# A change to a kernel

A Trainium2 kernel in raw Bass. Each change is traced through the code before it is run; then its result is given, and at the end why.

## The inputs

From the reference program:

~~~python
kernel_name = 'mk_adaln_d1_jaxref_r4_b06c38'
~~~

The reference program's inputs, by name, type and shape:

~~~text
L0_attn_x: float32 [1, 2048, 512]
L0_attn_w_qkv: float32 [512, 1536]
L0_attn_b_qkv: float32 [1536]
L0_attn_w_out: float32 [512, 512]
L0_attn_b_out: float32 [512]
L0_ffn_gate_up_packed: int32 [2816, 64]
L0_ffn_gate_up_scales: float16 [4, 2816]
L0_ffn_down_packed: int32 [512, 176]
L0_ffn_down_scales: float16 [11, 512]
L0_c: float32 [1, 512]
L0_wmod: float32 [512, 3072]
~~~

## The kernel

This version passes the check below. Parts that the changes do not touch are left out, as marked.

~~~python
from contextlib import ExitStack
import concourse.bass as bass
from concourse import mybir
P = 128
S, D, H = 2048, 512, 16
HD = D // H
KT = D // P
C = 512
TC = C // P
NC = S // C
ST = S // P
HG = P // HD
NG = H // HG
NI = 1408
IT = NI // P
GU = 2 * NI
WG = 16
NIB = 8
DN = IT * D // NG
PC = GU + DN
# ... lines 21 to 27 left out
F16, BF16, I32 = mybir.dt.float16, mybir.dt.bfloat16, mybir.dt.int32
# ... lines 29 to 31 left out
def phase_a(nc, io, keep):
    QK = 2 * KT
    QS = 4
    with ExitStack() as ctx:
        def sb(name, shape, dt=F32):
            return ctx.enter_context(nc.sbuf_tensor(name, shape, dt))
        def sem(name):
            return ctx.enter_context(nc.semaphore(name))
# ... lines 40 to 56 left out
        h_hi = sb("h_hi_a", [P, 2, KT, C], F32R)
        h_lo = sb("h_lo_a", [P, 2, KT, C], F32R)
# ... lines 59 to 102 left out
        def _(sp):
            for started in (*qk_out, *v_out):
                sp.sem_inc(started, 1)
            def load_x(i):
                sp.dma_start(xs[:, :, :], io["x"][bass.ds(i * C, C), :]
                             .rearrange("(t p) d -> p t d", p=P)).then_inc(x_loaded, 16)
            for t in range(TC):
                sp.dma_start(xs[:, t, :], io["x"][t * P:(t + 1) * P, :]).then_inc(x0_loaded[t], 16)
# ... lines 111 to 152 left out
        def _(act):
            act.sem_inc(qk_evac, 2)
            act.sem_inc(ht_done, 1)
            act.dma_start(c_row[:, :], io["c"].partition_broadcast(P)).then_inc(small_loaded, 16)
            act.dma_start(bias_qk[:, :], io["bias_qk"]).then_inc(small_loaded, 16)
            act.dma_start(bias_v[:, :], io["bias_v"].partition_broadcast(P)).then_inc(small_loaded, 16)
# ... lines 159 to 188 left out
            def chunk(i, more):
                for n in range(QK):
# ... lines 191 to 197 left out
                    nc.scalar.activation(qf[:, n % 2, :], qk_ps[n % 2][:, :], ACT.Identity,
                                         bias=bias_qk[:, n:n + 1],
                                         scale=HD ** -0.5 if n < KT else 1.0).then_inc(qk_evac, 1)
# ... lines 201 to 209 left out
        def _(dve):
            dve.sem_inc(v_evac, 2)
            dve.sem_inc(h_lo_done, 1)
            dve.sem_inc(qk_lo_done, 1)
            def statistics(i, t):
# ... lines 215 to 220 left out
                dve.sem_inc(stats_seen, 1)
                nc.vector.bn_aggr(mv[:, t, :], stats[:, t, :]).then_inc(mv_done, 1)
            def normalize(i):
                dve.wait_ge(sd_done, i + 1)
                nc.vector.reciprocal(rstd[:, 1, :], rstd[:, 0, :]).then_inc(rstd_done, 1)
                dve.wait_ge(rstd_done, i + 1)
                dve.wait_ge(tp_done, i * KT + 1)
                for t in range(TC):
                    nc.vector.tensor_scalar(xn[:, t, :], xs[:, t, :], mv[:, t, 0:1], rstd[:, 1, t:t + 1],
                                            ALU.subtract, ALU.mult).then_inc(xn_done, 1)
            def split_h(i, tiles=range(KT)):
# ... lines 232 to 234 left out
                for f in tiles:
                    dve.wait_ge(ht_done, i * KT + f + 2)
                    nc.vector.tensor_copy(h_hi[:, i % 2, f, :], ht[:, f, :]).then_inc(h_hi_done, 1)
# ... lines 238 to 245 left out
            def modulation(n):
                m = MOD_ORDER[n]
                dve.wait_ge(mod_loaded[n % 2], 16 * (n // 2) + 16)
                for f in range(KT):
# ... lines 250 to 252 left out
                    last = nc.vector.scalar_tensor_tensor(
                        out=mod_junk[:, :], in0=mod_w[:, n % 2, f, :], scalar=1.0, in1=c_row[:, :],
                        op0=ALU.mult, op1=ALU.mult, accum_out=mods[:, m, f:f + 1]).then_inc(clamp_step, 1)
# ... lines 256 to 273 left out
                else:
                    nc.vector.tensor_scalar(mods[:, m, :], mods[:, m, :], 1.0, None, ALU.mult).then_inc(mod_done, 1)
# ... lines 276 to 318 left out
        def _(pe):
            pe.sem_inc(tp_done, 1)
            pe.sem_inc(qk_ready, 1)
            pe.sem_inc(v_ready, 1)
# ... lines 323 to 330 left out
            def project(i, kind, n):
# ... lines 332 to 337 left out
                for f in range(KT):
                    if (kind, n) == UNITS[0]:
                        pe.wait_ge(h_lo_done, i * KT + f + 2)
                    if kind == "qk":
                        cols = slice(n * P, (n + 1) * P)
                        parts = [(w_hi[:, f, cols], h_hi[:, i % 2, f, :]), (w_lo[:, f, cols], h_hi[:, i % 2, f, :]),
                                 (w_hi[:, f, cols], h_lo[:, i % 2, f, :])]
                        out = qk_ps[n % 2]
                    else:
                        rows = slice(n * P, (n + 1) * P)
                        wv = slice(2 * D, 3 * D)
                        parts = [(h_hi[:, i % 2, f, rows], w_hi[:, f, wv]), (h_hi[:, i % 2, f, rows], w_lo[:, f, wv]),
# ... lines 350 to 364 left out
def attention_and_feed_forward(nc, io, keep):
    BR, XR, PR = 3, 3, 3
    STRIPS = [slice(n * HD, (n + 1) * HD) for n in range(P // HD)]
    ROWM = 3 * HD
    PIECES = 6
    PW = PC // PIECES
    DOWN_PIECES = DN // PW
    STEPS = [TC * (c + 1) for c in range(NC)]
    NSTEP = sum(STEPS)
    ROUND = [(g, c, k) for g in range(NG) for c in range(NC) for k in range(STEPS[c])]
    START = {(g, c): ROUND.index((g, c, 0)) for g in range(NG) for c in range(NC)}
    LAST = NG - 1
    def units(g, c):
        return [(g, c, t, j, b) for t in range(TC) for j in range(HG) for b in range(c + 1)]
    UNIT = [x for g in range(NG) for c in range(NC) for x in units(g, c)]
    AHEAD = 44
    PLAN = [[] for _ in ROUND]
    ROWS_AT = [[] for _ in ROUND]
    for g in range(NG):
        todo = [x for x in UNIT[AHEAD:] if x[0] == g]
        first, end = (0, START[0, 3] - 3) if g == 0 else (START[g - 1, 3] - 2, START[g, 3] - 2)
        for n, x in enumerate(todo):
            at = first + n * (end - first) // len(todo)
            PLAN[at].append(x)
            if x[2:] == (TC - 1, HG - 1, x[1]):
                ROWS_AT[at + 1].append(x[:2])
                assert at + 1 < START[x[:2]]
    ROW_ORDER = [(0, 0)] + [x for at in ROWS_AT for x in at]
    assert UNIT[len(units(0, 0)) - 1] == units(0, 0)[-1]
    PIECE_ORDER = [(2 * u + s, p) for u in range(NG // 2)
# ... lines 395 to 397 left out
    PIECES_AT = [[] for _ in ROUND]
    for n in range(NPIECE // 2):
        PIECES_AT[START[0, 3] + 5 * n if n < 8 else START[1, 3] + 4 * (n - 8)].append(n)
        PIECES_AT[START[2, 0] + 2 + 7 * n // 2].append(NPIECE // 2 + n)
    GATES_AT = START[1, 0]
    WO_AT = {START[LAST, 1] + 2 * k: k for k in range(KT)}
    BIAS_AT = START[LAST, 2] + 2
    SPLIT_AT = {START[LAST, 3] - 1: 0, START[LAST, 3]: 1}
    FRONT_AT = {START[LAST, 3] + 1 + 3 * t: t for t in range(TC)}
# ... lines 407 to 412 stand in the diff
        return (t + 1) * P if b == c else C
    LAG = 2
# ... lines 415 to 427 left out
    with ExitStack() as ctx:
        def sb(name, offset, shape, dt=F32):
            return nc.alloc_sbuf_tensor_at(name, shape, dt, offset=HOME + offset)
        def sem(name):
            return ctx.enter_context(nc.semaphore(name))
        q_st = [sb("q_st0", 0, [P, HG, S], F16), sb("q_st1", 69632, [P, HG, S], F16)]
        k_st = [sb("k_st0", 187008, [P, HG, S], F16), sb("k_st1", 86016, [P, HG, S], F16)]
        v_g = [sb("v_g0", 16384, [P, ST, P]), sb("v_g1", 102400, [P, ST, P])]
        w_gu_all = sb("w_gu", 24576, [P, KT * GU], F16)
        w_dn_all = sb("w_dn", 47104, [P, IT * D], F32R)
        prob = sb("prob", 110592, [P, PR, HG, C])
# ... lines 439 to 449 stand in the diff
        row_max = sb("row_max", 209792, [P, TC * HG])
        max16 = sb("max16", 209856, [P, TC * HG], F16)
        ones = sb("ones", 209888, [P, HD])
        shift = sb("shift", 210016, [P, 1], I32)
        full_scale = sb("full_scale", 210048, [P, 1], F16)
        sc16 = sb("sc16", 210080, [P, GU // P * KT], F16)
        sc = sb("sc", 210272, [P, GU // P * KT])
        eps = sb("eps_c", 210624, [P, 2])
        stats = sb("stats_c", 210656, [P, TC, 6])
        mv = sb("mv_c", 210752, [P, TC, 2])
# ... lines 460 to 465 stand in the diff
        xy = sb("xy", 16384, [P, KT, C])
# ... lines 467 to 474 stand in the diff
        h1 = sb("h1", 108544, [P, 2, C])
        h1_hi = sb("h1_hi", 112640, [P, HB, C], F32R)
# ... lines 477 to 482 left out
        def banks(*names):
            with ExitStack() as stack:
                return [stack.enter_context(nc.psum_tensor(name, [P, C], F32)) for name in names]
# ... lines 486 to 492 left out
        q_loaded = [sem(f"q_loaded{s}") for s in range(2)]
        k_loaded = [sem(f"k_loaded{s}") for s in range(2)]
        v_loaded = [sem(f"v_loaded{s}") for s in range(2)]
        packed_loaded = [sem(f"packed_loaded{n}") for n in range(2)]
        shift_loaded = sem("shift_loaded")
        wo_loaded = sem("wo_loaded")
        wo_split = sem("wo_split")
# ... lines 500 to 510 left out
        sc_ready = sem("sc_ready")
        rows_read = sem("rows_read")
        prob_ready = sem("prob_ready")
# ... lines 514 to 526 stand in the diff
        decoded = sem("decoded")
        scales_loaded = sem("scales_loaded")
        b_loaded = sem("b_loaded")
# ... lines 530 to 541 left out
        x1_done = sem("x1_done")
# ... lines 543 to 585 left out
        def _(sp):
            sp.dma_start(shift[:, :], io["shifts"]).then_inc(shift_loaded, 16)
            for cols, loaded in ((slice(0, C), first_loaded[0]), (slice(C, 2 * C), first_loaded[1]),
                                 (slice(2 * C, S), rest_loaded)):
                for stack, tile, parts in ((k_st[0], KT, (0, 1, 0)), (q_st[0], 0, (0, 0, 1))):
                    for n, part in enumerate(parts):
                        sp.dma_start(stack[n * HD:(n + 1) * HD, :, cols],
                                     io["qk_parts"][tile, part].rearrange("(j d) s -> d j s", j=HG)[:, :, cols])\
                          .then_inc(loaded, 16)
                if loaded is first_loaded[1]:
                    for s in range(2):
                        sp.dma_start(k_st[s][ROWM:ROWM + 1, :, :], io["minus_unit"]).then_inc(units_loaded, 16)
            sp.dma_start(v_g[0][:, :, :], io["v_rows"][:, 0:P].rearrange("(t p) d -> p t d", p=P))\
              .then_inc(v_loaded[0], 16)
            sp.dma_start(io["gate_row"].rearrange("g (f p) -> p g f", p=P), keep["gates"][:, :, :],
                         allow_slow_non_contiguous=True).then_inc(gates_sent, 16)
            sp.dma_start(gab[:, :], io["b_out"].partition_broadcast(P)).then_inc(b_loaded, 16)
            sp.dma_start(sc16[:, :], io["scales"]).then_inc(scales_loaded, 16)
# ... lines 604 to 627 stand in the diff
            def load_x(i):
                sp.dma_start(x1_rows(i, 0, TC), io["x"][bass.ds(i * C, C), :]
                             .rearrange("(t p) d -> p t d", p=P)).then_inc(x_loaded, 16)
            def tail(i, last=False):
                for t in range(TC):
# ... lines 633 to 636 left out
                    sp.dma_start(io["out"][bass.ds(i * C + t * P, P), :], ht[:, t, :]).then_inc(out_sent, 16)
            def chunk(i, first, last):
                if not last:
                    sp.wait_ge(tp_done, i * KT + KT)
                    sp.wait_ge(y_loaded, i * 16 + 16)
                    sp.sem_inc(xy_free, 1)
                    load_y(i + 1)
                if not first:
                    tail(i - 1)
                if not last:
                    sp.wait_ge(x_loaded, i * 16 + 16)
                    sp.sem_inc(x_free, 1)
                    load_x(i + 1)
# ... lines 650 to 661 stand in the diff
            tail(NC - 1, True)
# ... lines 663 to 669 stand in the diff
            nc.gpsimd.memset(eps[:, 0:1], EPS).then_inc(consts_c, 1)
            nc.gpsimd.memset(eps[:, 1:2], RMS_EPS).then_inc(consts_c, 1)
            nc.gpsimd.memset(full_scale[:, :], 2.0 ** 14).then_inc(full_scale_set, 1)
            pool.wait_ge(full_scale_set, 1)
            def values(n):
                return code[:, n % 2, :].bitcast(F16).rearrange("p (w h) -> p w h", h=2)[:, :, 1]
            def down_count(n):
                return n // (2 * PIECES) * (2 * DOWN_PIECES) + n % (2 * PIECES)
            def unpack(n):
                g, p = PIECE_ORDER[n]
                pool.wait_ge(masked, n + 1)
                nc.gpsimd.tensor_tensor(w_gu_all[:, g * GU + p * PW:g * GU + (p + 1) * PW], values(n),
                                        full_scale[:, :].to_broadcast([P, PW]), ALU.mult).then_inc(decoded, 1)
            def unpack_down(n):
                g, p = PIECE_ORDER[n]
                at = g * DN + p * PW - GU
                d = down_count(n)
                pool.wait_ge(scale_loaded, 16 * d + 16)
                pool.wait_ge(masked, n + 1)
                nc.gpsimd.tensor_tensor(down_val[:, :], values(n), down_scale[:, :], ALU.mult).then_inc(decoded, 1)
                pool.wait_ge(decoded, n + 3)
                if d + 1 < NG * DOWN_PIECES:
                    load_scale(d + 1)
                high = w_dn_all[:, at:at + PW]
                nc.gpsimd.tensor_copy(high, down_val[:, :]).then_inc(down_hi_done, 1)
# ... lines 695 to 697 left out
                nc.gpsimd.tensor_tensor(down_lo[:, :], down_val[:, :], high.bitcast(F32),
                                        ALU.subtract).then_inc(down_lo_done, 1)
                pool.wait_ge(down_lo_done, d + 2)
                pool.dma_start(io["w_dn_lo"][:, at:at + PW], down_lo[:, :]).then_inc(down_out, 16)
            def load_scale(d):
# ... lines 703 to 720 stand in the diff
                    pool.wait_ge(gates_loaded, 16)
                nc.gpsimd.tensor_tensor(wo_stage[:, k, :], wo_stage[:, k, :], gate_rows[:, 0, :], ALU.mult)\
                  .then_inc(wo_split, 1)
                pool.wait_ge(wo_split, 3 * k + 1)
                nc.gpsimd.tensor_copy(wo_hi[:, k, :], wo_stage[:, k, :]).then_inc(wo_split, 1)
                pool.wait_ge(wo_split, 3 * k + 2)
                nc.gpsimd.tensor_tensor(wo_lo[:, k, :], wo_stage[:, k, :], wo_hi[:, k, :].bitcast(F32),
                                        ALU.subtract).then_inc(wo_split, 1)
# ... lines 729 to 734 left out
            def hidden(i, o):
                pool.wait_ge(silu_done, i * IT + o + 1)
                pool.wait_ge(d_read, i * ND + DB + d_place(o, 1, KT - 1) + 1)
                nc.gpsimd.tensor_tensor(h1[:, o % 2, :], h1[:, o % 2, :], gu[:, o % 2, 1, :], ALU.mult)\
# ... lines 739 to 742 left out
                                        ALU.subtract).then_inc(h1_lo_done, 1)
            def finish(i, tiles=range(TC)):
# ... lines 745 to 750 stand in the diff
                        hidden(i, o - 1)
                        low(i, o - 1)
                    if not first and o == 3:
                        finish(i - 1)
# ... lines 755 to 767 stand in the diff
                        load_piece(n + 2)
                    if n % (2 * PIECES) < 2 * DOWN_PIECES:
# ... lines 770 to 776 left out
            pool.wait_ge(step_done, NG * NSTEP + NSTEP + PR)
            pool.wait_ge(down_out, 16 * NG * DOWN_PIECES)
            for (a, b), loaded in zip(LO_PARTS, lo_loaded):
                pool.dma_start(w_dn_lo[:, a:b, :], io["w_dn_lo"].rearrange("p (t o) -> p t o", t=IT)[:, a:b, :])\
                  .then_inc(loaded, 16)
# ... lines 782 to 787 left out
        def _(act):
            act.sem_inc(prob_ready, 1)
            act.sem_inc(y_copied, 1)
            act.sem_inc(sums_copied, 1)
            act.sem_inc(a_read, 1)
            entry = [0]
            def rows(g, c):
                act.wait_ge(sc_ready, entry[0] + 1)
                for j in range(HG):
                    nc.scalar.copy(q_st[g % 2][ROWM:ROWM + 1, j, c * C:(c + 1) * C],
                                   sc_ps[entry[0] % BR][j * HD:j * HD + 1, :]).then_inc(rows_read, 1)
                entry[0] += 1
            def exponentials(at, g, c, k):
                for j in range(HG):
                    act.wait_ge(sc_ready, entry[0] + 1)
                    if j == 0:
                        act.wait_ge(step_done, at + NSTEP + 1)
                    nc.scalar.activation(prob[:, at % PR, j, lo(c, k):C], sc_ps[entry[0] % BR][:, lo(c, k):C],
                                         ACT.Exp).then_inc(prob_ready, 1)
                    entry[0] += 1
# ... lines 808 to 816 stand in the diff
                nc.scalar.activation(rstd[:, 0, :], mv[:, :, 1], ACT.Sqrt, bias=eps[:, 0:1]).then_inc(sd_done, 1)
            def modulate(i, f):
# ... lines 819 to 855 left out
            def chunk(i, first, last):
                if not first:
# ... lines 858 to 860 left out
                for o in range(IT + 1):
# ... lines 862 to 873 left out
                    if (o, 1) in TAIL_AT and not first:
# ... lines 875 to 877 left out
                    if (o, 1) in TP_AT and not last:
                        if TP_AT[o, 1] == 0 and not first:
# ... lines 880 to 886 left out
            for at, (g, c, k) in enumerate(ROUND):
                exponentials(at, g, c, k)
                if k == 0 and at:
                    copy_out(*ROUND[at - 1][:2])
# ... lines 891 to 895 left out
            copy_out(LAST, NC - 1)
# ... lines 897 to 910 left out
                                     scale=DOWN_SCALE ** 2 / D).then_inc(rms_done, 1)
        @block.vector
# ... lines 913 to 920 stand in the diff
            dve.wait_ge(shift_loaded, 16)
# ... lines 922 to 933 stand in the diff
                for g, c, t, j, b in todo:
                    n = unit[0]
                    dve.wait_ge(mx_ready, n + 1)
                    nc.vector.reduce_max(max_part[:, t * HG + j, b:b + 1], mx_ps[n % XR][:, 0:bank_width(c, t, b)], X)\
                      .then_inc(mx_free, 1)
                    unit[0] += 1
                    if (t, j, b) == (TC - 1, HG - 1, c):
                        dve.wait_ge(mx_free, n + 1 + MX0 + XR)
                        nc.vector.reduce_max(row_max[:, :], max_part[:, :, 0:c + 1], X).then_inc(row_max_done, 1)
                        chunks[0] += 1
# ... lines 944 to 960 stand in the diff
                dve.wait_ge(scales_loaded, 16)
                nc.vector.tensor_tensor(gab[:, :], gab[:, :], gate_rows[:, 0, :], ALU.mult).then_inc(gab_done, 1)
                nc.vector.tensor_scalar(gate_rows[:, 1, :], gate_rows[:, 1, :], DOWN_SCALE, None, ALU.mult)\
                  .then_inc(gate_scaled, 1)
                nc.vector.tensor_copy(sc[:, :], sc16[:, :]).then_inc(scaled, 1)
            def split_y(i, t):
# ... lines 967 to 969 left out
                cols = slice(t * P, (t + 1) * P)
                nc.vector.tensor_copy(y_hi[:, t % 2, :, :], xy[:, :, cols]).then_inc(y_hi_done, 1)
                dve.wait_ge(y_hi_done, i * TC + t + 1)
                nc.vector.tensor_tensor(y_lo[:, t % 2, :, :], xy[:, :, cols], y_hi[:, t % 2, :, :].bitcast(F32),
                                        ALU.subtract).then_inc(y_lo_done, 1)
            def residual(i, t):
                dve.wait_ge(prod_ready, i * TC + t + 2)
                dve.wait_ge(bias_added, i * TC + t + 1)
                nc.vector.tensor_tensor(row_tile(i, t), row_tile(i, t), front_bank(i, t)[:, :], ALU.add)\
                  .then_inc(x1_done, 1)
            def statistics(i, t):
                dve.wait_ge(x1_done, i * TC + t + 2)
                dve.sem_inc(rows_seen, 1)
                nc.vector.bn_stats(stats[:, t, :], row_tile(i, t)).then_inc(stats_done, 1)
                dve.wait_ge(stats_done, i * TC + t + 1)
                dve.sem_inc(rows_seen, 1)
                nc.vector.bn_aggr(mv[:, t, :], stats[:, t, :]).then_inc(mv_done, 1)
            def normalize(i):
                dve.wait_ge(sd_done, i + 1)
                nc.vector.reciprocal(rstd[:, 1, :], rstd[:, 0, :]).then_inc(rstd_done, 1)
                dve.wait_ge(rstd_done, i + 1)
                dve.wait_ge(y_lo_done, i * TC + TC)
                for t in range(TC):
                    nc.vector.tensor_scalar(xy[:, t, :], row_tile(i, t), mv[:, t, 0:1], rstd[:, 1, t:t + 1],
                                            ALU.subtract, ALU.mult).then_inc(xn_done, 1)
            def split_h(i):
                for f in range(KT):
                    dve.wait_ge(ht_done, i * KT + f + 1)
                    nc.vector.tensor_copy(h_hi[:, f, :], ht[:, f, :]).then_inc(h_hi_done, 1)
                    dve.wait_ge(h_hi_done, i * KT + f + 1)
                    nc.vector.tensor_tensor(h_lo[:, f, :], ht[:, f, :], h_hi[:, f, :],
                                            ALU.subtract).then_inc(h_lo_done, 1)
            def add_group(i, o, s, k):
# ... lines 1003 to 1008 left out
                nc.vector.scalar_tensor_tensor(out=gu[:, o % 2, s, :], in0=d_ps[n % DB][:, :],
                                               scalar=sc_gu[:, s * IT + o, k:k + 1], in1=gu[:, o % 2, s, :],
                                               op0=ALU.mult, op1=ALU.add).then_inc(d_read, 1)
# ... lines 1012 to 1015 left out
            def tail_norm(i, tiles):
                if 0 in tiles:
                    dve.wait_ge(rms_done, i + 1)
                    nc.vector.reciprocal(rms[:, 1, :], rms[:, 0, :]).then_inc(rms_inv, 1)
                    dve.wait_ge(rms_inv, i + 1)
                for t in tiles:
                    nc.vector.scalar_tensor_tensor(out=ht[:, t, :], in0=ht[:, t, :], scalar=rms[:, 1, t:t + 1],
                                                   in1=gate_rows[:, 1, :], op0=ALU.mult, op1=ALU.mult)\
                      .then_inc(normed, 1)
            def hidden_last(i, o):
                dve.wait_ge(silu_done, i * IT + o + 1)
                dve.wait_ge(d_read, i * ND + DB + d_place(o, 1, KT - 1) + 1)
                nc.vector.tensor_tensor(h1[:, o % 2, :], h1[:, o % 2, :], gu[:, o % 2, 1, :], ALU.mult)\
# ... lines 1029 to 1032 left out
            def rows_last(i):
                dve.wait_ge(out_sent, i * (16 * TC))
                for t in range(TC):
                    dve.wait_ge(rms_done, i + t + 1)
                    nc.vector.reciprocal(rms[:, 1, t:t + 1], rms[:, 0, t:t + 1]).then_inc(rms_inv, 1)
                    dve.wait_ge(rms_inv, i + t + 1)
                    nc.vector.scalar_tensor_tensor(out=ht[:, t, :], in0=acc_ps[t][:, :], scalar=rms[:, 1, t:t + 1],
                                                   in1=gate_rows[:, 1, :], op0=ALU.mult, op1=ALU.mult)\
# ... lines 1041 to 1044 left out
            def chunk(i, first, last):
                if not first:
                    acc_out(i - 1)
                for o in range(IT):
                    for k in range(1, KT):
                        for s in range(2):
                            add_group(i, o, s, k)
                        if not first and (o, k) == (3, 1):
                            tail_norm(i - 1, (2, 3))
                        if not last:
                            place = o * (KT - 1) + k - 1
                            for (tile, slot), t in PROD_AT.items():
# ... lines 1057 to 1061 left out
                                if after == 2 and t + 2 < TC:
                                    split_y(i + 1, t + 2)
                            if o == 3 and k < KT - 1:
# ... lines 1065 to 1072 stand in the diff
                    split_h(i + 1)
            maxima(UNIT[:AHEAD])
            for at in range(len(ROUND)):
# ... lines 1076 to 1078 left out
                if at in SPLIT_AT:
                    split_y(0, SPLIT_AT[at])
                for part in range(KT):
# ... lines 1082 to 1089 stand in the diff
                    t = FRONT_AT[at]
                    if t + 2 < TC:
                        split_y(0, t + 2)
# ... lines 1093 to 1104 left out
        def _(pe):
            pe.sem_inc(step_done, NSTEP + PR)
            pe.sem_inc(prod_ready, 1)
            unit, exps, copies = [0], [0], [0]
            readers = []
            def unit_scores(x):
# ... lines 1111 to 1116 left out
                for m, strip in enumerate(STRIPS):
                    last = nc.tensor.matmul(mx_ps[bank][strip, 0:w], q_st[s][0:ROWM, j, q0 + m * HD:q0 + (m + 1) * HD],
                                            k_st[s][0:ROWM, j, b * C:b * C + w], start=True, stop=(b < c),
                                            tile_position=(0, m * HD))
                if b == c:
                    for m, strip in enumerate(STRIPS):
                        last = nc.tensor.matmul(mx_ps[bank][strip, w - P:w], keep["identb"][:, strip],
                                                keep["mask_qk"][:, :], start=False, stop=True, tile_position=(0, m * HD))
# ... lines 1125 to 1129 left out
            def maxima(todo):
                for x in todo:
# ... lines 1132 to 1134 left out
                    if g and x[1:] == (0, 0, 0, 0):
                        pe.wait_ge(q_loaded[g % 2], 48 * ((g - 1) // 2 + 1))
                        pe.wait_ge(k_loaded[g % 2], 48 * ((g - 1) // 2 + 1))
# ... lines 1138 to 1150 left out
            def scores(g, c, k, heads):
                a, s = lo(c, k), g % 2
                for j in heads:
                    bank = sc_ps[len(readers) % BR]
                    wait_free()
                    if k == 0 and j == 0:
                        pe.wait_ge(rows_read, HG * (ROW_ORDER.index((g, c)) + 1))
# ... lines 1158 to 1170 left out
            def values_product(at):
                g, c, k = ROUND[at]
                a = lo(c, k)
                pe.wait_ge(prob_ready, HG * at + HG + 1)
                if k == c == 0:
                    pe.wait_ge(v_loaded[g % 2], g // 2 * 16 + 16)
                if k == 0:
                    pe.wait_ge(y_copied, g * NC + c + 1)
# ... lines 1179 to 1182 left out
            def sums(at):
                g, c, k = ROUND[at]
                a = lo(c, k)
                if k == 0:
                    pe.wait_ge(sums_copied, g * NC + c + 1)
# ... lines 1188 to 1191 left out
                last.then_inc(step_done, 1)
            def out_product(i, t):
                if isinstance(i, int) and i == 0:
                    if t == 0:
                        pe.wait_ge(wo_split, 3 * KT)
                        pe.wait_ge(mx_free, MX0 + XR + len(UNIT))
                    elif t == TC - 1:
                        pe.wait_ge(x1_done, 2)
                elif t:
                    pe.wait_ge(x1_done, i * TC + t + 1)
# ... lines 1202 to 1207 left out
            def transposes(i, f):
                if f == 0:
                    pe.wait_ge(x1_done, i * TC + TC + 1)
# ... lines 1211 to 1216 left out
            def group_sum(i, o, s, k):
                cols = slice((s * IT + o) * P, (s * IT + o + 1) * P)
                if o == s == 0:
                    pe.wait_ge(h_lo_done, i * KT + k + 1)
                if k:
                    n = d_place(o, s, k)
                    if isinstance(i, int) and i == 0 and n == 0:
                        pe.wait_ge(y_copied, NG * NC + 1)
                        pe.wait_ge(sums_copied, NG * NC + 1)
# ... lines 1226 to 1233 left out
            def down(i, t, r, first):
# ... lines 1235 to 1241 left out
                for (a, _), loaded in zip(LO_PARTS, lo_loaded):
                    if (t, r) == (a, 0) and first:
                        pe.wait_ge(loaded, 16)
# ... lines 1245 to 1275 left out
            for at, (g, c, k) in enumerate(ROUND):
# ... lines 1277 to 1292 left out
            values_product(len(ROUND) - 1)
            sums(len(ROUND) - 1)
# ... lines 1295 to 1297 left out
            pe.wait_ge(down_hi_done, NG * DOWN_PIECES)
# ... lines 1299 to 1302 left out
def adaln_layer(nc, io):
    with ExitStack() as ctx:
        def sb(name, shape, dt=F32):
            return ctx.enter_context(nc.sbuf_tensor(name, shape, dt))
        keep = {
            "ident": sb("ident", [P, P]), "ident16": sb("ident16", [P, P], F16), "identb": sb("identb", [P, P], BF16),
            "mask_qk": sb("mask_qk", [P, P], BF16), "mask_kq": sb("mask_kq", [P, P], BF16),
            "gates": sb("gates", [P, 2, KT]), "ffn_mod": sb("ffn_mod", [P, 2, KT]),
# ... lines 1311 to 1317 stand in the diff
def kernel(L0_attn_x, L0_attn_w_qkv, L0_attn_b_qkv, L0_attn_w_out, L0_attn_b_out, L0_ffn_gate_up_packed,
           L0_ffn_gate_up_scales, L0_ffn_down_packed, L0_ffn_down_scales, L0_c, L0_wmod):
# ... lines 1320 to 1326 left out
    a = {k: np.asarray(v) for k, v in locals().items() if k.startswith("L0_")}
    gu = a["L0_ffn_gate_up_packed"][gu_order].T.reshape(KT, WG, GU)
    dn = a["L0_ffn_down_packed"][fo].T.reshape(IT, WG, D).transpose(1, 0, 2).reshape(WG, NG, DN).transpose(1, 0, 2)
    gus = a["L0_ffn_gate_up_scales"][:, gu_order].reshape(KT, GU // P, P).transpose(2, 1, 0).reshape(P, -1)
    arrays = {
# ... lines 1332 to 1337 left out
        "w_out": a["L0_attn_w_out"][:, fo].reshape(KT, P, D),
        "b_out": a["L0_attn_b_out"][fo],
        "minus_unit": np.full((1, HG, S), -M_UNIT, np.float16),
        "packed": np.tile(np.concatenate([gu, dn], axis=2), (1, NIB, 1)),
# ... lines 1342 to 1345 left out
    arrays = {k: np.ascontiguousarray(v) for k, v in arrays.items()}
    nc = bacc.Bacc("TRN2", target_bir_lowering=False, num_devices=1)
    io = {k: nc.dram_tensor(f"in_{k}", v.shape, mybir.dt.from_np(v.dtype), kind="ExternalInput").ap()
          for k, v in arrays.items()}
    io["out"] = nc.dram_tensor("out_0", (S, D), F32, kind="ExternalOutput").ap()
    adaln_layer(nc, io)
    r = run_bass_kernel_spmd(nc, [{f"in_{k}": v for k, v in arrays.items()}], core_ids=[0])
# ... lines 1353 to 1355 left out
~~~

## The check

Each version is built for the chip and then run in the instruction-level simulator with its race detector on. The run must end, and the outputs must be finite and agree with the reference within bounds. A version can fail by a data race, a semaphore race, a deadlock, NaN or inf, wrong values, a read of memory that it has not written, or a refusal by the build. The simulator fills memory that was never written with NaN and refuses most reads of bytes that still belong to an earlier tile. The race detector takes semaphore waits and drains, with what follows from them, as order. Queue order serves between TensorE's matmuls and transposes, except in the row-tile case below; on another engine it does not order a compute instruction's write after an earlier compute instruction's read, whatever the distance. It also counts as data races, when nothing orders them, two engines on one PSUM bank and 32-partition quadrant, reads included; two matmuls from different row tiles of one tiling mode into one bank and quadrant; and two Pool instructions in which different Q7 cores both read or both write the same 16 partitions, the cores being counted from each operand's start partition. A wait on an engine's compute instruction covers its earlier compute instructions. Most reads of SBUF or PSUM bytes last written under another tensor's name are refused, padding included.

## Change 1, to the kernel above

~~~diff
--- before.py
+++ after.py
@@ -407,6 +407,8 @@
     MX0 = 1000
     PACE = 2
     DELAY = 2
+    COPIED = 0
+    FOLD, TURN, SPREAD, SCALE, SEND = (COPIED + n for n in (1, 4, 3, 6, 7))
     def lo(c, k):
         return max(0, k - TC * c) * P
     def bank_width(c, t, b):
@@ -439,11 +441,11 @@
         y = sb("y", 159744, [P, 2, C])
         sums_sb = sb("sums_sb", 163840, [P, C])
         packed = sb("packed", 165888, [P, 2, PW], I32)
-        bits = sb("bits", 171520, [P, PW], I32)
-        code = sb("code", 174336, [P, 2, PW], I32)
-        down_val = sb("down_val", 179968, [P, PW])
-        down_scale = sb("down_scale", 182784, [P, PW], F16)
-        down_lo = sb("down_lo", 184192, [P, PW], F32R)
+        code = sb("code", 171520, [P, 2, PW], I32)
+        down_val = sb("down_val", 177152, [P, PW])
+        down_scale = sb("down_scale", 179968, [P, PW], F16)
+        down_lo = sb("down_lo", 181376, [P, PW], F32R)
+        recip = sb("recip", 184192, [P, C])
         gate_rows = sb("gate_rows", 203392, [P, 2, D])
         gab = sb("gab", 207488, [P, D])
         max_part = sb("max_part", 209536, [P, TC * HG, NC])
@@ -460,6 +462,7 @@
         rstd = sb("rstd_c", 210784, [P, 2, TC])
         sq = sb("sq", 210816, [P, TC])
         rms = sb("rms", 210848, [P, 2, TC])
+        folded = sb("folded", -64, [P, C // HD])
         wo_hi = sb("wo_hi", 0, [P, KT, D], F32R)
         wo_lo = sb("wo_lo", 8192, [P, KT, D], F32R)
         wo_stage = sb("wo_stage", 16384, [P, KT, D])
@@ -467,8 +470,8 @@
         x1 = sb("x1", 187008, [P, 2 * TC, D])
         y_hi = sb("y_hi", 165888, [P, 2, KT, P], F32R)
         y_lo = sb("y_lo", 169984, [P, 2, KT, P], F32R)
-        h_hi = sb("h_hi_c", 174336, [P, KT, C], F16)
-        h_lo = sb("h_lo_c", 178432, [P, KT, C], F16)
+        h_hi = sb("h_hi_c", 174080, [P, KT, C], F16)
+        h_lo = sb("h_lo_c", 178176, [P, KT, C], F16)
         w_dn_lo = sb("w_dn_lo_sb", 69632, [P, IT, D], F32R)
         ht = sb("ht_c", 92160, [P, KT, C])
         gu = sb("gu", 100352, [P, 2, 2, C])
@@ -514,13 +517,16 @@
         step_done = sem("step_done")
         y_copied = sem("y_copied")
         sums_copied = sem("sums_copied")
+        sums_out = sem("sums_out")
+        folded_loaded = sem("folded_loaded")
         recip_done = sem("recip_done")
+        recip_out = sem("recip_out")
+        recip_loaded = sem("recip_loaded")
         gates_sent = sem("gates_sent")
         gates_loaded = sem("gates_loaded")
         gate_scaled = sem("gate_scaled")
         y_done = sem("y_done")
-        y_out = sem("y_out")
-        y_free = sem("y_free")
+        y_out = [sem(f"y_out{n}") for n in range(2)]
         shifted = sem("shifted")
         masked = sem("masked")
         full_scale_set = sem("full_scale_set")
@@ -604,24 +610,42 @@
             sp.wait_ge(gates_sent, 16)
             sp.dma_start(gate_rows[:, :, :].rearrange("p g d -> p (g d)"),
                          io["gate_row"].rearrange("g d -> (g d)").partition_broadcast(P)).then_inc(gates_loaded, 16)
-            def load(g):
+            def load(g, n):
                 s = g % 2
-                progress = max(0, g - 1) * NSTEP + NSTEP + PR
-                for n, part in enumerate((0, 1, 0)):
-                    sp.wait_ge(step_done, progress + 2 * PACE * n)
-                    sp.dma_start(k_st[s][n * HD:(n + 1) * HD, :, :],
-                                 io["qk_parts"][g + KT, part].rearrange("(j d) s -> d j s", j=HG))\
-                      .then_inc(k_loaded[s], 16)
-                    part = (0, 0, 1)[n]
-                    sp.wait_ge(step_done, progress + 2 * PACE * n + PACE)
-                    sp.dma_start(q_st[s][n * HD:(n + 1) * HD, :, :],
-                                 io["qk_parts"][g, part].rearrange("(j d) s -> d j s", j=HG))\
-                      .then_inc(q_loaded[s], 16)
-                sp.wait_ge(step_done, progress + 6 * PACE)
-                sp.dma_start(v_g[s][:, :, :], io["v_rows"][:, g * P:(g + 1) * P].rearrange("(t p) d -> p t d", p=P))\
-                  .then_inc(v_loaded[s], 16)
-            for g in range(1, NG):
-                load(g)
+                sp.wait_ge(step_done, max(0, g - 1) * NSTEP + PACE * n + NSTEP + PR)
+                if n == 6:
+                    sp.dma_start(v_g[s][:, :, :], io["v_rows"][:, g * P:(g + 1) * P].rearrange("(t p) d -> p t d", p=P))\
+                      .then_inc(v_loaded[s], 16)
+                else:
+                    stack, tile, parts, loaded = ((k_st, g + KT, (0, 1, 0), k_loaded),
+                                                  (q_st, g, (0, 0, 1), q_loaded))[n % 2]
+                    sp.dma_start(stack[s][n // 2 * HD:(n // 2 + 1) * HD, :, :],
+                                 io["qk_parts"][tile, parts[n // 2]].rearrange("(j d) s -> d j s", j=HG))\
+                      .then_inc(loaded[s], 16)
+            def fold(n):
+                sp.wait_ge(sums_copied, n + 2)
+                sp.dma_start(io["sums_row"][:, :], sums_sb[:, :]).then_inc(sums_out, 16)
+                sp.wait_ge(sums_out, 16 * n + 16)
+                for j in range(HG):
+                    sp.dma_start(folded[j * HD:(j + 1) * HD, :],
+                                 io["sums_row"][j * HD, :].rearrange("(i e) -> i e", i=HD)).then_inc(folded_loaded, 16)
+            def spread(n):
+                sp.wait_ge(recip_done, n + 1)
+                sp.dma_start(io["recip_row"].rearrange("j (i e) -> (j i) e", i=HD), folded[:, :]).then_inc(recip_out, 16)
+                sp.wait_ge(recip_out, 16 * n + 16)
+                sp.wait_ge(y_done, n + 1)
+                for j in range(HG):
+                    sp.dma_start(recip[j * HD:(j + 1) * HD, :], io["recip_row"][j, :].partition_broadcast(HD))\
+                      .then_inc(recip_loaded, 16)
+            for at in range(START[LAST, 1] - 1):
+                for g in range(1, NG):
+                    if (at - max(0, g - 1) * NSTEP) in range(0, 7 * PACE, PACE):
+                        load(g, (at - max(0, g - 1) * NSTEP) // PACE)
+                for (g, c), start in START.items():
+                    if at == start + STEPS[c] + FOLD:
+                        fold(g * NC + c)
+                    if at == start + STEPS[c] + SPREAD:
+                        spread(g * NC + c)
             def load_y(i):
                 sp.dma_start(xy[:, :, :], io["y_cols"][:, bass.ds(i * C, C)]
                              .rearrange("(f p) s -> p f s", p=P)).then_inc(y_loaded, 16)
@@ -650,12 +674,18 @@
             sp.wait_ge(step_done, LAST * NSTEP + NSTEP + PR)
             sp.dma_start(wo_stage[:, :, :], io["w_out"].rearrange("k p d -> p k d")).then_inc(wo_loaded, 16)
             load_x(0)
+            fold(LAST * NC)
+            spread(LAST * NC)
             sp.wait_ge(wo_split, 3 * KT)
-            sp.wait_ge(y_out, 16 * (LAST * NC + 1))
+            sp.wait_ge(y_out[0], 8 * LAST * NC + 16)
             load_y(0)
-            sp.wait_ge(y_out, 16 * (LAST * NC + 2))
+            for c in range(1, NC):
+                fold(LAST * NC + c)
+                spread(LAST * NC + c)
+            sp.wait_ge(y_out[1], 8 * LAST * NC + 16)
             chunk(0, True, False)
-            sp.wait_ge(y_out, 16 * NG * NC)
+            for n in range(2):
+                sp.wait_ge(y_out[n], 8 * NG * NC)
             with sp.Fori(1, NC - 1) as i:
                 chunk(i, False, False)
             chunk(NC - 1, False, True)
@@ -663,7 +693,6 @@
             sp.wait_ge(out_sent, 16 * NC * TC)
         @block.gpsimd
         def _(pool):
-            pool.sem_inc(y_free, 2)
             for started in (h1_done, h1_lo_done):
                 pool.sem_inc(started, 1)
             pool.sem_inc(down_lo_done, 1)
@@ -703,18 +732,16 @@
                 pool.dma_start(down_scale[:, :], io["down_scales"][d * PW:(d + 1) * PW].partition_broadcast(P))\
                     .then_inc(scale_loaded, 16)
             def load_piece(n):
-                pool.wait_ge(shifted, n + 1)
+                if n >= 2:
+                    pool.wait_ge(masked, n - 1)
                 g, p = PIECE_ORDER[n]
                 pool.dma_start(packed[:, n % 2, :], io["packed"][g, :, p * PW:(p + 1) * PW])\
                     .then_inc(packed_loaded[n % 2], 16)
             def send(n):
-                if n:
-                    pool.wait_ge(y_out, 16 * n)
-                    pool.sem_inc(y_free, 1)
                 pool.wait_ge(y_done, n + 2)
                 g, c = divmod(n, NC)
                 pool.dma_start(io["y_cols"][g * P:(g + 1) * P, c * C:(c + 1) * C], y[:, c % 2, :])\
-                    .then_inc(y_out, 16)
+                    .then_inc(y_out[n % 2], 16)
             def gate_out_weights(k):
                 if k == 0:
                     pool.wait_ge(wo_loaded, 16)
@@ -745,6 +772,7 @@
                 for t in tiles:
                     pool.wait_ge(normed, i * TC + t + 1)
                     nc.gpsimd.tensor_tensor(ht[:, t, :], ht[:, t, :], row_tile(i, t), ALU.add).then_inc(out_ready, 1)
+            OVER = [n for n in range(NG * NC - NC, NG * NC) if START[LAST, n % NC] + STEPS[n % NC] + SEND >= len(ROUND)]
             def chunk(i, first, last):
                 for o in range(IT + 1):
                     if o >= 1 and not (last and o == IT):
@@ -755,13 +783,14 @@
                     if not last and o == 4:
                         add_bias(i + 1)
                     if first and o == 6:
-                        send(NG * NC - 1)
+                        for n in OVER:
+                            send(n)
             load_scale(0)
             load_piece(0)
             load_piece(1)
             for at in range(len(ROUND)):
                 for (g, c), start in START.items():
-                    if at == start + STEPS[c] + DELAY - 1:
+                    if at == start + STEPS[c] + SEND:
                         send(g * NC + c)
                 for n in PIECES_AT[at]:
                     if n + 2 < NPIECE:
@@ -808,9 +837,11 @@
             def copy_out(g, c):
                 n = g * NC + c
                 act.wait_ge(step_done, START[g, c] + STEPS[c] + NSTEP + PR)
-                act.wait_ge(y_free, n + 1)
+                if n >= 2:
+                    act.wait_ge(y_out[n % 2], 16 * (n // 2))
                 nc.scalar.copy(y[:, c % 2, :], y_ps[:, :]).then_inc(y_copied, 1)
-                act.wait_ge(y_done, n + 1)
+                if n:
+                    act.wait_ge(sums_out, 16 * n)
                 nc.scalar.copy(sums_sb[:, :], sum_ps[:, :]).then_inc(sums_copied, 1)
             def deviation(i):
                 act.wait_ge(mv_done, i * TC + TC)
@@ -913,8 +944,7 @@
         def _(dve):
             nc.vector.memset(ones[:, :], 1.0).then_inc(consts, 1)
             dve.sem_inc(mx_free, MX0 + XR)
-            dve.sem_inc(shifted, 2)
-            for started in (y_done, recip_done, x1_done):
+            for started in (y_done, x1_done):
                 dve.sem_inc(started, 1)
             dve.sem_inc(decoded, 2)
             dve.sem_inc(d_read, DB)
@@ -922,12 +952,12 @@
             def decode(n, half):
                 if half == 0:
                     dve.wait_ge(packed_loaded[n % 2], 16 * (n // 2) + 16)
-                    nc.vector.tensor_scalar(bits[:, :], packed[:, n % 2, :], shift[:, :], 3,
+                    nc.vector.tensor_scalar(packed[:, n % 2, :], packed[:, n % 2, :], shift[:, :], 3,
                                             ALU.logical_shift_left, ALU.arith_shift_right).then_inc(shifted, 1)
                 else:
-                    dve.wait_ge(shifted, n + 3)
+                    dve.wait_ge(shifted, n + 1)
                     dve.wait_ge(decoded, n + 1)
-                    nc.vector.tensor_scalar(code[:, n % 2, :], bits[:, :], 0x8E000000 - 2 ** 32, None,
+                    nc.vector.tensor_scalar(code[:, n % 2, :], packed[:, n % 2, :], 0x8E000000 - 2 ** 32, None,
                                             ALU.bitwise_and).then_inc(masked, 1)
             unit, chunks = [0], [0]
             def maxima(todo):
@@ -944,17 +974,13 @@
                         dve.wait_ge(row_max_done, chunks[0])
                         nc.vector.tensor_scalar(max16[:, :], row_max[:, :], 1.0 / M_UNIT, None, ALU.mult)\
                           .then_inc(max16_done, 1)
-            def normalize_heads(g, c, quarter):
-                n = g * NC + c
-                if quarter == 0:
-                    dve.wait_ge(sums_copied, n + 2)
-                cols = slice(quarter * P, (quarter + 1) * P)
-                nc.vector.reciprocal(sums_sb[:, cols], sums_sb[:, cols]).then_inc(recip_done, 1)
-                if quarter == KT - 1:
-                    dve.wait_ge(recip_done, KT * n + KT + 1)
-                    dve.wait_ge(y_copied, n + 2)
-                    nc.vector.tensor_tensor(y[:, c % 2, :], y[:, c % 2, :], sums_sb[:, :], ALU.mult)\
-                      .then_inc(y_done, 1)
+            def invert_sums(n):
+                dve.wait_ge(folded_loaded, 16 * HG * (n + 1))
+                nc.vector.reciprocal(folded[:, :], folded[:, :]).then_inc(recip_done, 1)
+            def scale_heads(n):
+                dve.wait_ge(recip_loaded, 16 * HG * (n + 1))
+                dve.wait_ge(y_copied, n + 2)
+                nc.vector.tensor_tensor(y[:, n % NC % 2, :], y[:, n % NC % 2, :], recip[:, :], ALU.mult).then_inc(y_done, 1)
             def gates():
                 dve.wait_ge(gates_loaded, 16)
                 dve.wait_ge(b_loaded, 16)
@@ -1065,8 +1091,10 @@
                                 split_y(i + 1, k - 1)
                     if not first and o == 2:
                         tail_norm(i - 1, (0, 1))
-                    if first and 1 <= o <= KT:
-                        normalize_heads(LAST, NC - 1, o - 1)
+                    if first and o == 2:
+                        invert_sums(NG * NC - 1)
+                    if first and o == 4:
+                        scale_heads(NG * NC - 1)
                     if not last and o == NORM_AT:
                         normalize(i + 1)
                 if not last:
@@ -1082,8 +1110,10 @@
                     a, b = len(todo) * part // KT, len(todo) * (part + 1) // KT
                     maxima(todo[a:b])
                     for (g, c), start in START.items():
-                        if at == start + STEPS[c] + DELAY - 1:
-                            normalize_heads(g, c, part)
+                        if at == start + STEPS[c] + TURN and part == 0:
+                            invert_sums(g * NC + c)
+                        if at == start + STEPS[c] + SCALE and part == 0:
+                            scale_heads(g * NC + c)
                     for n in PIECES_AT[at] if part % 2 == 0 else []:
                         decode(n, part // 2)
                 if at in FRONT_AT:
@@ -1311,7 +1341,8 @@
         }
         io["w_dn_lo"] = nc.dram_tensor("w_dn_lo", [P, IT * D], F32R, kind="Internal").ap()
         for name, shape, dt in (("qk_parts", [2 * KT, 2, P, S], F16), ("v_rows", [S, D], F32), ("y_cols", [D, S], F32),
-                                ("gate_row", [2, D], F32)):
+                                ("gate_row", [2, D], F32),
+                                ("sums_row", [P, C], F32), ("recip_row", [HG, C], F32)):
             io[name] = nc.dram_tensor(name, shape, dt, kind="Internal").ap()
         phase_a(nc, io, keep)
         attention_and_feed_forward(nc, io, keep)
~~~

### Trace

1. The hunks in order.
 - Constants: COPIED, FOLD, TURN, SPREAD, SCALE, SEND.
 - Layout: `bits` goes; `code`, `down_val`, `down_scale`, `down_lo` move down; `recip` is added at 184192; `folded` is added at -64; `h_hi_c`, `h_lo_c` move down 256 bytes.
 - Semaphores: `sums_out`, `folded_loaded`, `recip_out`, `recip_loaded`; `y_out` becomes a pair; `y_free` goes.
 - SP: `load(g, n)`, `fold`, `spread`, a loop over `at`, then a tail for the last group.
 - Pool: `load_piece` waits on `masked`; `send` loses its completion wait; OVER.
 - ACT: `copy_out` waits on `y_out` and `sums_out`.
 - DVE: in-place `decode`; `invert_sums` and `scale_heads` replace `normalize_heads`; the last pair moves to o == 2 and o == 4.
 - DRAM: `sums_row`, `recip_row`.

2. Numbers. HD = 32, KT = 4, TC = 4, NC = 4, HG = 4, NG = 4, LAST = 3. STEPS = 4, 8, 12, 16 and NSTEP = 40. START[g, c] = 40g + 0, 4, 12, 24. Let E(n) = start + STEPS[c]: 4, 12, 24, 40, 44, 52, 64, 80, 84, 92, 104, 120, 124, 132, 144, 160 for n = 0..15. The tuple `(1, 4, 3, 6, 7)` gives FOLD = 1, TURN = 4, SPREAD = 3, SCALE = 6, SEND = 7.

3. Layout. PC = 2816 + 1408 = 4224 and PW = 704, so one I32 row is 2816 bytes. `packed` runs 165888..171520, `code` to 177152, `down_val` to 179968, `down_scale` to 181376, `down_lo` to 184192, `recip` to 186240. `k_st0` starts at 187008. These fit without overlap. `folded` is 64 bytes just below HOME; HOME's value is left out, so that placement is not decided here.

4. Does moving `h_lo_c` put it over something new? It now runs 178176..182272, over `down_scale` and the first 896 bytes of `down_lo`; before, `h_lo_c` ended at 182528, below the old `down_scale` at 182784. The last `pool.dma_start(io["w_dn_lo"][:, at:at + PW], down_lo[:, :])` is waited for in print only by `pool.wait_ge(down_out, 16 * NG * DOWN_PIECES)`, after Pool's loop. Whether DVE's `split_h(0)` follows that wait depends partly on left-out lines. This is a possible race, but it belongs to the feed-forward start, after round 160.

5. In-place decode. `decode(n, 0)` waits `packed_loaded`, shifts `packed` onto itself, and `decode(n, 1)` waits `shifted, n + 1`, which is n + 1 shifts now that the initial increment is gone. `load_piece(n)` for n = 2 waits `masked, 1`: piece 0 has been masked, and slot 0 is free. This closes.

6. Trip n = 0 of the new sums path.
 - ACT `copy_out` at round 4 copies the sums, and `sums_copied` goes 1 to 2.
 - SP at 5: `fold(0)` waits 2, sends, waits `sums_out` 16, then issues four loads for `folded_loaded` 64.
 - DVE at 8: `invert_sums(0)` waits 64, and `recip_done` becomes 1.
 - SP at 7: `spread(0)` waits `recip_done` 1, then `recip_out` 16, then `y_done` 1 (its initial increment), and issues four broadcasts for `recip_loaded` 64.
 - DVE at 10: `scale_heads(0)` waits 64 and `y_copied` 2; `y_done` becomes 2. Pool at 11 sends on `y_done` 2.
 SP may block inside iteration 7 until DVE reaches 8, but DVE's rounds up to 8 need no SP command placed between 7 and 8 that PE would be short of: the loads of group 1 are first used from about START[0, 3] - 2 = 22. No cycle arises.

7. Reuse of the shared buffers. `sums_sb` is rewritten by `copy_out(n)` after `sums_out` 16n, so the send of n - 1 has landed. `folded` is rewritten after `recip_out` 16n, which SP awaited in `spread(n - 1)`. `recip_row` is rewritten by `spread(n)` after `recip_done` n + 1; DVE issues `invert_sums(n)` after `scale_heads(n - 1)`, which waited for the n-th set of broadcasts. The tightest spot is n = 4: scale(3) at 46, invert(4) at 48. `recip` is rewritten after `y_done` n + 1. All of these close.

8. The y buffers. `copy_out(n)` waits `y_out[n % 2]` at 16 * (n // 2), which is n // 2 sends of that parity. For n = 5 that is send(1) and send(3); send(3) is at 47 and copy_out(5) at 52. This closes. For SP's tail, `y_out[0]` at 8 * 12 + 16 = 112 is seven sends, n = 0, 2, .. 12, as intended.

9. The SP loop's last trips. `for at in range(START[LAST, 1] - 1)`: START[3, 1] = 124, so the range is `range(123)` and the last `at` is 122. The loads end at 80 + 12 = 92, inside it. For n = 11, (g, c) = (2, 3): E = 104 + 16 = 120. `fold(11)` fires at 120 + 1 = 121, inside. `spread(11)` needs `at == 120 + 3 = 123`, which is not in the range. Does the tail issue it? After the loop SP runs `fold(LAST * NC)` and `spread(LAST * NC)`, that is 12, then `for c in range(1, NC)` gives 13, 14, 15. So `spread(11)` is issued nowhere.

10. Consequence. DVE's loop over `range(len(ROUND))` reaches at = 120 + 6 = 126 and calls `scale_heads(11)`, waiting `recip_loaded` ≥ 16 * 4 * 12 = 768. The spreads 0..10 have supplied 64 * 11 = 704. The next source is `spread(12)`. SP passes `step_done` 163 and `fold(12)` if ACT has copied n = 12 at round 124, then `spread(12)` waits `recip_done` ≥ 13. `recip_done` has no initial increment now and counts one per `invert_sums`; at 126 DVE has run inverts 0..11, so it is 12. `invert_sums(12)` stands at 128, behind the blocked `scale_heads(11)`. SP waits for DVE and DVE waits for SP, with no other increment of either semaphore in any printed line.

11. Could a different START or constant rescue it? ROUND is built in (g, c, k) order, so START is as computed, and COPIED = 0. Both follow from printed lines. The cycle does not depend on timing.

12. Other places. OVER holds only n = 15 (160 + 7 ≥ 160; 144 + 7 = 151 is not), and chunk(0) at o == 6 sends it after `scale_heads` at o == 4. `invert_sums` and `scale_heads` are ordinary VectorE ops on SBUF with matching fp32 shapes. The DRAM rearranges are [512] as 32 by 16 and [4, 512] as 128 by 16, which fit `folded`.

13. Weighing. The lost `spread(11)` stops DVE at round 126 on every schedule. The `down_lo` question of step 4 would be met only afterwards, and `folded`'s place below HOME is open but not shown to be wrong. The forecast is a run that never ends, with DVE on `recip_loaded` and SP on `recip_done`.

Verdict before the run: it deadlocks (chance of passing: 3 in 100).

### Result

The version failed with a data race.

~~~text
RaceCondition: Single-core race (core 0)
WRITE(sums_row) without proper synchronization with prior op READ(sums_row) that updates folded_loaded to 720, but this WRITE only waited on folded_loaded >= 704. Both are SDMA packets (numbered per (queue, engine) ring, over the whole run, in the order their producers registered them): prior is packets on HWDGE queue of SP (qSPDynamicHW) engines 0,1,2,3,4,5,6,7,8,9,10,11,12,13,14,15 (#217 on engine 0); current is packets on HWDGE queue of SP (qSPDynamicHW) engines 0,1,2,3,4,5,6,7,8,9,10,11,12,13,14,15 (#223 on engine 0): the two DMAs spray these bytes over their engines differently (or the si [cut]
Prior Instruction I-1907 :  SP DMACopy wait:S[sums_out]>=192 out=[dt.float32@folded_1650_set:[[16, 32], [1, 16]]] in=[dt.float32@sums_row_set:[[16, 32], [1, 16]]] queue=qSPDynamicHW mode=Copy oob_is_err=True cce_op=AluOpType.bypass single_packet=False ant_dge_precooked=True  update:S[folded_loaded]+=16
Current Instruction I-1915 :  SP DMACopy wait:S[sums_copied]>=14 out=[dt.float32@sums_row_set:[[512, 128], [1, 512]]] in=[dt.float32@sums_sb_1627_set:[[512, 128], [1, 512]]] queue=qSPDynamicHW mode=Copy oob_is_err=True cce_op=AluOpType.bypass single_packet=False ant_dge_precooked=True  update:S[sums_out]+=16
~~~

## Trying a fix

Step 9 found it: `spread(11)` is issued nowhere. Its `recip_done` wait would order `fold(12)` (`sums_copied` 14) after the reads of `fold(11)` (`sums_out` 192, `folded_loaded` 720); only 704 is covered. The loop must reach 123. The message is cut.

~~~diff
--- before.py
+++ after.py
@@ -638,5 +638,5 @@
                     sp.dma_start(recip[j * HD:(j + 1) * HD, :], io["recip_row"][j, :].partition_broadcast(HD))\
                       .then_inc(recip_loaded, 16)
-            for at in range(START[LAST, 1] - 1):
+            for at in range(START[LAST, 0] + SPREAD + 1):
                 for g in range(1, NG):
                     if (at - max(0, g - 1) * NSTEP) in range(0, 7 * PACE, PACE):
~~~

The range becomes 124, so iteration 123 issues `spread(11)`, whose wait for `recip_done` 12 covers `folded_loaded` 768 before `fold(12)` rewrites `sums_row`. The four broadcasts raise `recip_loaded` to 768 for `scale_heads(11)`, and the tail's counts then agree. DVE reaches `invert_sums(11)` without needing SP's tail. Two risks stay: `h_lo` now lies over `down_lo`, and `folded` lies below HOME. The counts weigh for a pass. Chance of passing: 83 in 100.

The patched version passed the check.

The run confirms that the extra trip, 123, closes the cycle and the race in the check; the patched version was not run on a chip. It cures the fault: the missing stage is back and nothing of the change is undone. The loads of `wo_stage` and `x` now follow `spread(11)`, so they are issued only after DVE's `invert_sums(11)` in round 124. The run did not test the layout hunks alone, and no other printed place shows the same slip.

## Why change 1 failed

`fold` has no wait of its own for the readers of `sums_row`. The guard is `sp.wait_ge(recip_done, n + 1)` in the preceding `spread`, because DVE increments `recip_done` only after `folded_loaded` has reached 64(n + 1). ACT's increments of `sums_copied` follow its wait on `sums_out`, which proves only that the write of `sums_row` landed, not that the folded reads did. Before the change there was no `sums_row`: `normalize_heads` inverted the sums in `sums_sb`, and `copy_out` waited on `y_done` before rewriting them.

The Trainium skill's DMA page says that nothing orders DMAs across the 16 engines, and the message gives different spraying of these bytes as one reason, so a chip could mix the sums. By the code the failing version would also hang, though its run reported only the race.

The trace in hindsight. Step 9 found the cause, but steps 10 and 13 ranked its consequences wrongly. Step 10 noted that SP passes `fold(12)` before blocking in `spread(12)`, yet did not ask what `fold(12)` overwrites. The deadlock argued there follows from the code, but the unordered write is issued earlier.

Step 7 reviewed `sums_sb`, `folded`, `recip_row` and `recip`, leaving out `sums_row`. It closed `folded` through waits in `spread(n - 1)`, assuming that every n has one; step 9 disproved that for n = 12, and step 7 was not reopened.

Step 4 asked only what `h_lo_c` newly covers. It did not look at `h_hi_c`, which now ends at 178176 and newly covers the bytes 177152..178176 of `down_val`; `h_lo_c` covers the rest of `down_val`, but it already overlapped `down_val` in the old layout. Nor did it look at `y_lo`, which did not move but now covers the start of `code`, where `bits` used to lie. The patched version leaves that layout alone and passed, so the possible race of step 4 was not reported.

To carry over. When software-pipelined stages are split between a loop and a tail, list which indices each stage receives; for a missing index, find the next access that relied on its waits before forecasting the later hang.
